# A change to a kernel

A Trainium2 kernel in Tile. Each change is traced through the code before it is run; then its result is given, and at the end why.

## The inputs

From the reference program:

~~~python
kernel_name = 'mk_decoder_postln_d4_seqx_r8_a9c818'
~~~

The reference program's inputs, by name, type and shape:

~~~text
x: float32 [16, 64, 128]
ctx_1024: float32 [16, 64, 128]
mask_BxSx1_ff1: float32 [16, 64, 1]
mask_BxS2_bk0: bool [16, 64]
mask_SxS2_bk1: bool [64, 64]
mask_Bx1xSxS2_ik1: int32 [16, 1, 64, 64]
L0_attn_Wq_w: float32 [128, 128]
L0_attn_Wq_b: float32 [128]
L0_attn_Wk_w: float32 [128, 128]
L0_attn_Wk_b: float32 [128]
L0_attn_Wv_w: float32 [128, 128]
L0_attn_Wv_b: float32 [128]
L0_attn_Wo_w: float32 [128, 128]
L0_attn_Wo_b: float32 [128]
L0_attn_Ww_w: float32 [16, 128]
L0_attn_Ww_b: float32 [16]
L0_attn_Wr_w: float32 [16, 128]
L0_attn_Wr_b: float32 [16]
L0_xattn_WQ: float32 [128, 128]
L0_xattn_bQ: float32 [128]
L0_xattn_WK: float32 [128, 128]
L0_xattn_bK: float32 [128]
L0_xattn_WV: float32 [128, 128]
L0_xattn_bV: float32 [128]
L0_xattn_WO: float32 [128, 128]
L0_xattn_bO: float32 [128]
L0_ffn_wqkv: float32 [2, 128, 1536]
L0_ffn_q_scale: float32 [2, 64]
L0_ffn_k_scale: float32 [2, 64]
L0_ffn_wo: float32 [2, 512, 128]
L0_ffn_ln_g: float32 [2, 128]
L0_ffn_ln_b: float32 [2, 128]
L0_ffn_w1: float32 [2, 128, 682]
L0_ffn_b1: float32 [2, 682]
L0_ffn_w2: float32 [2, 341, 128]
L0_ffn_b2: float32 [2, 128]
L1_attn_W_qkv: float32 [384, 128]
L1_xattn_Wq: float32 [128, 128]
L1_xattn_bq: float32 [128]
L1_xattn_Wk: float32 [128, 128]
L1_xattn_bk: float32 [128]
L1_xattn_Wv: float32 [128, 128]
L1_xattn_bv: float32 [128]
L1_xattn_Wo: float32 [128, 128]
L1_xattn_bo: float32 [128]
L1_ffn_scores: float32 [512, 8]
L1_ffn_expert_weights: float32 [512, 2]
L1_ffn_top_experts: int32 [512, 2]
L1_ffn_w1: float32 [128, 1024]
L1_ffn_w2: float32 [1024, 128]
L2_attn_W_in: float32 [128, 128]
L2_attn_b_in: float32 [128]
L2_attn_W_out: float32 [128, 128]
L2_attn_b_out: float32 [128]
L2_attn_decay: float32 []
L2_attn_mix: float32 []
L2_xattn_Wqkv: float32 [128, 384]
L2_xattn_bqkv: float32 [384]
L2_xattn_Wo: float32 [128, 128]
L2_xattn_bo: float32 [128]
L2_ffn_w_router: float32 [16, 128]
L2_ffn_gate_up_proj: float32 [16, 128, 512]
L2_ffn_down_proj: float32 [16, 256, 128]
L2_ffn_w_gate: float32 [256, 128]
L2_ffn_w_up: float32 [256, 128]
L2_ffn_w_down: float32 [128, 256]
L3_attn_W_q: float32 [128, 128]
L3_attn_W_k: float32 [128, 128]
L3_attn_W_v: float32 [128, 128]
L3_attn_W_o: float32 [128, 128]
L3_attn_b_o: float32 [128]
L3_attn_rel_emb: float32 [511, 8]
L3_xattn_Wq: float32 [128, 128]
L3_xattn_Wk: float32 [128, 128]
L3_xattn_Wv: float32 [128, 128]
L3_xattn_Wo: float32 [128, 128]
L3_ffn_Wg: float32 [8, 128]
L3_ffn_W1: float32 [8, 128, 512]
L3_ffn_b1: float32 [8, 512]
L3_ffn_W2: float32 [8, 512, 128]
L3_ffn_b2: float32 [8, 128]
~~~

## The kernel

This version passes the check below. Parts that the changes do not touch are left out, as marked.

~~~python
from contextlib import ExitStack
import numpy as np
import concourse.bacc as bacc
import concourse.bass as bass
import concourse.tile as tile
from concourse import mybir
from concourse._compat import with_exitstack
from concourse.bass_utils import run_bass_kernel_spmd
F32 = mybir.dt.float32
BF16 = mybir.dt.bfloat16
I32 = mybir.dt.int32
U8 = mybir.dt.uint8
AF = mybir.ActivationFunctionType
ALU = mybir.AluOpType
AX = mybir.AxisListType
PSUM = bass.MemoryType.PSUM
DRAM = bass.MemoryType.DRAM
P = 128
B, S, D = 16, 64, 128
N = B * S
HALF = 512
# ... lines 22 to 25 left out
class Kernel:
    def __init__(self, ctx, tc, dram, where):
        self.ctx, self.tc, self.nc, self.dram, self.where = ctx, tc, tc.nc, dram, where
        nc = self.nc
        self.keep = ctx.enter_context(tc.tile_pool(name="keep", bufs=1))
        self.xp = ctx.enter_context(tc.tile_pool(name="xp", bufs=2))
        self.lnp = ctx.enter_context(tc.tile_pool(name="lnp", bufs=2))
        self.scratch = ctx.enter_context(tc.tile_pool(name="scratch", bufs=1, space=DRAM))
        self.tiles = {}
        self.local = ExitStack()
        self.lbp = self.local.enter_context(tc.tile_pool(name="lbp", bufs=2, side="right"))
        self.early = ExitStack()
        self.lap = self.early.enter_context(tc.tile_pool(name="lap", bufs=1, side="right"))
        self.x, self.xt = [], []
        for h in range(2):
            x = self.xp.tile([P, HALF], F32, tag=f"x{h}", name=f"x_in{h}", bufs=1)
# ... lines 42 to 50 stand in the diff
        for h in range(2):
            xt = self.xp.tile([P, 4, D], F32, tag=f"xt{h}", name=f"xt_in{h}")
            nc.sync.dma_start(
                out=xt,
                in_=dram["x"][h * HALF : (h + 1) * HALF, :].rearrange("(a p) d -> p a d", p=P),
# ... lines 56 to 58 left out
        self.wide = self.keep.tile([P, wide.shape[1]], F32, tag="wide", name="wide")
        nc.sync.dma_start(
            out=self.wide, in_=bass.AP(wide.tensor, wide.offset, [[0, P], [1, wide.shape[1]]])
        )
        self.load_small()
        self.load("w1", "local", "w2", "w3", "w4", "w6")
        self.eps = self.keep.tile([P, 1], F32, tag="eps", name="eps")
        nc.gpsimd.memset(self.eps, EPS)
        self.minus = self.keep.tile([P, 1], F32, tag="minus", name="minus")
        nc.gpsimd.memset(self.minus, -0.5)
        self.expert_memory(dram["zeros"])
        self.before = self.keep.tile([P, P], BF16, tag="before", name="before")
        nc.gpsimd.tensor_copy(self.before, self.g("upper"))
        self.ones_b = self.keep.tile([P, P], BF16, tag="ones_b", name="ones_b")
        nc.gpsimd.memset(self.ones_b, 1.0)
# ... lines 74 to 80 stand in the diff
                in_=bass.AP(src.tensor, src.offset + S * j, [[0, 64], [P, 8], [1, S]]),
# ... lines 82 to 90 stand in the diff
            nc.sync.dma_start(
                out=self.kp[rows, :, :],
                in_=bass.AP(kp.tensor, kp.offset + words * j, [[0, 64], [2 * words, 8], [1, words]]),
            )
            nc.sync.dma_start(out=self.am[rows, :], in_=am)
        self.scalars = keep.tile([P, 2], F32, tag="scalars", name="scalars")
        for i, name in enumerate(("decay", "mix")):
            src = dram[name]
            nc.sync.dma_start(
                out=self.scalars[:, i : i + 1],
                in_=bass.AP(src.tensor, src.offset, [[0, P], [1, 1]]),
            )
# ... lines 103 to 110 stand in the diff
                    [P, src.shape[1]], F32, tag=pack, name=pack
                )
            self.nc.sync.dma_start(out=t, in_=src)
            self.tiles[pack] = t
    def g(self, name):
        pack, at, width = self.where[name]
        return self.tiles[pack][:, at : at + width]
    def spread(self, name):
        _, at, width = self.where[name]
        return self.wide[:, at : at + width]
    def xcat(self, t):
        return self.x[t // 8][:, (t % 8) * S : (t % 8) * S + S]
    def row(self, name):
        _, at, width = self.where[name]
        return self.rows[:, at : at + width]
# ... lines 126 to 130 left out
    def bias_rows(self, out, name):
        ones = self.g("one")[0:1, : out.shape[0]]
        self.nc.tensor.matmul(out, ones, self.row(name), start=False, stop=True)
    def base(self, bias, tag):
        if bias is None:
            return self.xt
        out = []
        for h in range(2):
            t = self.lnp.tile([P, 4, D], F32, tag=f"base{h}", name=f"base_{tag}{h}", bufs=1)
            self.nc.gpsimd.tensor_tensor(
                t, self.xt[h], self.spread(bias).unsqueeze(1).to_broadcast([P, 4, D]), ALU.add
# ... lines 142 to 144 left out
    def close(self, pool, h, y, tag):
        nc = self.nc
        stats = self.lnp.tile([P, 4, 6], F32, tag=f"stats{h}", name=f"stats_{tag}{h}")
        mv = self.lnp.tile([P, 4, 2], F32, tag=f"mv{h}", name=f"mv_{tag}{h}")
        rstd = self.lnp.tile([P, 4], F32, tag=f"rstd{h}", name=f"rstd_{tag}{h}")
        xt = self.xp.tile([P, 4, D], F32, tag=f"xt{h}", name=f"xt_{tag}{h}")
        for i in range(4):
            nc.vector.bn_stats(stats[:, i, :], y[:, i, :])
        for i in range(4):
            nc.vector.bn_aggr(mv[:, i, :], stats[:, i, :])
        nc.gpsimd.tensor_tensor(
            rstd, mv[:, :, 1], self.eps.to_broadcast([P, 4]), ALU.add
        )
        nc.gpsimd.tensor_tensor(rstd, rstd, self.minus.to_broadcast([P, 4]), ALU.pow)
        for i in range(4):
            nc.vector.tensor_scalar(
                xt[:, i, :], y[:, i, :], mv[:, i, 0:1], rstd[:, i : i + 1], ALU.subtract, ALU.mult
            )
        self.xt[h] = xt
        if tag == "tt":
            return
        ps = self.psum(pool, f"px_{tag}{h}")
        for i in range(4):
            nc.tensor.transpose(ps[:, bass.ts(i, P)], xt[:, i, :], self.g("ident"))
        x = self.xp.tile([P, HALF], F32, tag=f"x{h}", name=f"x_{tag}{h}", bufs=1)
        nc.scalar.copy(x, ps)
        self.x[h] = x
    def project(self, pool, h, w, src, tag):
        ps = pool.tile([P, 4, D], F32, tag="t", name=f"po_{tag}{h}")
        for i in range(4):
            at = h * HALF + i * P
# ... lines 176 to 186 left out
    def unit_rows(self, work, pool, t, blocks, tag):
        nc = self.nc
        for h in range(2):
            c = bass.ts(h, HALF)
            sq = work.tile([P, HALF], F32, tag="usq", name=f"usq_{tag}{h}")
            nc.scalar.activation(sq, t[:, c], AF.Square)
            ss = self.psum(pool, f"uss_{tag}{h}")
# ... lines 194 to 199 left out
    def linear_attention(self):
        nc, tc, x = self.nc, self.tc, list(self.x)
        with (
            tc.tile_pool(name="la", bufs=2) as work,
            tc.tile_pool(name="la1", bufs=1) as one,
            tc.tile_pool(name="la_t", bufs=4, space=PSUM) as pt,
            tc.tile_pool(name="la_a", bufs=1, space=PSUM) as pa,
            tc.tile_pool(name="la_o", bufs=2, space=PSUM) as po,
        ):
# ... lines 209 to 224 left out
            blk8 = self.g("blk8")
            out = None
            for gr in range(8):
# ... lines 228 to 271 left out
                am = work.tile([P, 8, P], F32, tag="am", name=f"la_am{gr}")
# ... lines 273 to 285 left out
                if gr % 4 == 3:
                    at = slice((gr // 4) * 32, (gr // 4) * 32 + 32)
                    nc.vector.tensor_tensor(att_bs[:, at, :], out, r_bs[:, at, :], ALU.mult)
            self.project_close(pt, self.g("L0a_wo"), att, "L0a_bo", "la")
    def choose(self, tag, work, pt, wr, E, top):
        nc, x = self.nc, list(self.x)
        ps = pt.tile([P, 8, E], F32, tag="t", name=f"{tag}_pl")
# ... lines 293 to 300 left out
        for k in range(top):
# ... lines 302 to 308 left out
            first = work.tile([P, 8], F32, name=f"{tag}_first{k}")
# ... lines 310 to 320 left out
    def place(self, tag, work, pt, hots, E, tiles):
# ... lines 322 to 329 left out
        nc.tensor.matmul(pp, self.before, every, start=True, stop=False)
# ... lines 331 to 349 left out
        at = work.tile([P, 8, E], F32, name=f"{tag}_at")
# ... lines 351 to 353 left out
        slots = []
        for k, hot in enumerate(hots):
            own = work.tile([P, 8, E], F32, name=f"{tag}_own{k}")
# ... lines 357 to 397 left out
        rows = one.tile([P, tiles, D], F32, name=f"{tag}_rows")
# ... lines 399 to 407 left out
                nc.tensor.transpose(ps[:, bass.ts(i, P)], rows[:, j + i, :], self.g("ident"))
# ... lines 409 to 419 left out
    def switch_ffn(self):
        nc, tc, x = self.nc, self.tc, list(self.x)
        E, T = 16, 23
        with (
            tc.tile_pool(name="sw1", bufs=1) as one,
            tc.tile_pool(name="sw", bufs=3) as work,
            tc.tile_pool(name="sw_a", bufs=2, space=PSUM) as pa,
            tc.tile_pool(name="sw_t", bufs=6, space=PSUM) as pt,
# ... lines 428 to 475 left out
                    nc.tensor.transpose(pT[:, bass.ts(f, P)], hid[:, bass.ts(f, P)], self.g("ident"))
# ... lines 477 to 513 left out
    def top2_ffn(self):
        nc, tc = self.nc, self.tc
        E, T = 8, 23
        with (
            tc.tile_pool(name="tt1", bufs=1) as one,
            tc.tile_pool(name="tt", bufs=3) as work,
            tc.tile_pool(name="tt_a", bufs=2, space=PSUM) as pa,
            tc.tile_pool(name="tt_t", bufs=6, space=PSUM) as pt,
        ):
# ... lines 523 to 537 left out
            w1, w2 = self.tt_w1, self.tt_w2.rearrange("p e c m -> p (e c m)")
            for k in range(T):
                e = nc.tensor.value_load(owner[0:1, k : k + 1], min_val=0, max_val=E - 1)
                ps = self.psum(pt, f"tt_ph{k}")
                at = bass.ds(e * HALF, HALF)
# ... lines 543 to 547 left out
                    nc.tensor.transpose(pT[:, bass.ts(f, P)], hid[:, bass.ts(f, P)], self.g("ident"))
# ... lines 549 to 593 left out
        self.sw_gu = self.moe.tile([P, 16 * HALF], F32, tag="w1", name="sw_gu")
        self.sw_dn = self.moe.tile([P, 16, 2, D], F32, tag="w2", name="sw_dn")
# ... lines 596 to 606 left out
        self.tt_w1 = self.moe.tile([P, 8 * HALF], F32, tag="w1", name="tt_w1")
        self.tt_w2 = self.moe.tile([P, 8, 4, D], F32, tag="w2", name="tt_w2")
# ... lines 609 to 617 left out
    def open_work(self):
# ... lines 619 to 621 left out
        self.wp = enter(tc.tile_pool(name="wp", bufs=2))
        self.pp = enter(tc.tile_pool(name="pp", bufs=1, space=PSUM))
    def open_moe(self, name):
        self.moe_stack = ExitStack()
        self.moe = self.moe_stack.enter_context(
            self.tc.tile_pool(name=f"moe_{name}", bufs=1, side="right")
# ... lines 628 to 630 left out
    def bank(self, shape, name, tag="t", bufs=2):
        return self.pp.tile(shape, F32, tag=tag, name=name, bufs=bufs)
    def two(self, name):
        return self.pp.tile([P, 2, HALF], F32, tag="s", name=name, bufs=3)
    def drive(self, *streams, lead=0):
        live = list(streams)
# ... lines 637 to 663 left out
    def turn(self, src, name):
        ps = self.bank([P, HALF], name)
        for i in range(4):
            self.nc.tensor.transpose(ps[:, bass.ts(i, P)], src[:, i, :], self.g("ident"))
        return ps
    def norm(self, h, y, stats, tag):
        nc = self.nc
        st, mv, rstd = stats
# ... lines 672 to 684 left out
        ps = self.turn(self.xt[h], f"px_{tag}{h}")
# ... lines 686 to 691 left out
    def whole(self, h, ps, base, tag, to="x"):
# ... lines 693 to 705 left out
    def out_bias(self, tag, has_v):
# ... lines 707 to 711 left out
        wo = self.g(f"{tag}_wo").rearrange("p (a j m) -> p a j m", a=2, j=2)
        bv = self.g(f"{tag}_bv")
        ps = self.bank([P, D], f"{tag}_bvo")
# ... lines 715 to 721 left out
    def masks(self):
        nc, keep = self.nc, self.keep
# ... lines 724 to 729 left out
        kp = self.wp.tile([P, 8, S], F32, tag="kf0", name="kp_f", bufs=1)
        am = keep.tile([P, 2, S], F32, tag="amf", name="am_f")
        kt = keep.tile([P, 8], F32, tag="ktf", name="kt_f")
# ... lines 733 to 738 left out
        nc.vector.tensor_scalar(mp, kp, -BIG, None, ALU.mult)
        ko = self.wp.tile([P, 8, S], F32, tag="kf1", name="kpT_f", bufs=1)
        nc.vector.tensor_tensor(
            ko,
            kt.unsqueeze(2).to_broadcast([P, 8, S]),
            am[:, 1, :].unsqueeze(1).to_broadcast([P, 8, S]),
# ... lines 745 to 748 left out
        for i, name in enumerate(("mask_i", "mask_iT")):
            src = self.wp.tile([P, 8, S], I32, tag=f"hs{i}", name=f"raw{i}", bufs=1)
            nc.sync.dma_start(out=src, in_=self.dram[name].rearrange("(a p) k -> p a k", p=P))
            t = keep.tile([P, 8, S], BF16, tag=f"mz{i}", name=f"mz{i}")
            nc.vector.tensor_scalar(t, src, 0.0, -BIG, ALU.is_equal, ALU.mult)
            mz.append(t)
        ca = []
        for i, name in enumerate(("causal", "causalT")):
            t = keep.tile([P, 1, S], BF16, tag=name, name=f"{name}_b")
# ... lines 758 to 760 left out
    def small(self):
        nc, keep = self.nc, self.keep
        for name, width in (("ident", P), ("sel32", 2 * S), ("sel64", 2 * S), ("delta", 4)):
            t = keep.tile([P, width], BF16, tag=f"{name}_b", name=f"{name}_b")
# ... lines 765 to 767 left out
        for h in range(2):
            for n in range(3):
                t = keep.tile([P, P], BF16, tag=f"neg{h}{n}", name=f"neg{h}{n}")
# ... lines 771 to 773 left out
    def turned_max(self, h, mx, groups, name):
        nc = self.nc
        neg = self.neg[h][self.neg_at[h] % 3]
        self.neg_at[h] += 1
        cols = neg.rearrange("p (g r) -> p g r", g=groups)
        nc.vector.tensor_copy(cols[:, :, 0:8], mx)
        nc.vector.tensor_tensor(cols[:, :, 8:16], mx, cols[:, :, 0:8], ALU.subtract)
# ... lines 781 to 793 stand in the diff
        nc = self.nc
        heads, per, wide = D // hd, 32 // hd, hd + 1
        pairs = 8 // per
        units = 4 // pairs
        width = per * S
        T = pairs * P
        wp = self.wp
        kv = self.x[h] if kv is None else kv
        qk = []
        for n, src in (("k", kv), ("q", self.x[h])):
            ps = self.bank([P, HALF], f"{tag}_p{n}{h}")
            nc.tensor.matmul(ps, self.g(f"{tag}_w{n}"), src, start=True, stop=True)
            t = wp.tile([P, HALF], F32, tag=f"{n}f{h}", name=f"{tag}_{n}{h}", bufs=1)
            if bias:
                nc.scalar.activation(t, ps, AF.Identity, bias=self.g(f"{tag}_b{n}"))
            else:
                nc.scalar.copy(t, ps)
# ... lines 811 to 817 left out
        ps = self.bank([P, 4, D], f"{tag}_pv{h}")
        for i in range(4):
            nc.tensor.matmul(ps[:, i, :], kv[:, bass.ts(i, P)], self.g(f"{tag}_wv"), start=True, stop=True)
        for j in range(2):
            r = slice(64 * j, 64 * j + 64)
            nc.gpsimd.memset(v5[r, :, :, j, hd], 1.0)
            nc.scalar.copy(
# ... lines 825 to 842 left out
        def products(u, gs, sc, still, moving, m, last):
# ... lines 844 to 850 left out
            for pr in range(pairs):
                for j in range(2):
                    for g in gs:
                        r = slice(32 * g, 32 * g + 32)
                        at = (pr * 2 + j) * S
# ... lines 856 to 865 left out
        def scores(u):
# ... lines 867 to 869 left out
            for gs in self.halves(h):
                both = self.two(f"{nm}s{gs[0]}")
                sc = {g: both[:, g % 2, :] for g in gs}
# ... lines 873 to 878 left out
        def weights(u, mT):
# ... lines 880 to 882 left out
            for gs in self.halves(h):
                e = wp.tile([P, 2, HALF], F32, tag=f"e{h}", name=f"{nm}e{gs[0]}", bufs=3)
                both = self.two(f"{nm}t{gs[0]}")
                sc = {g: both[:, g % 2, :] for g in gs}
# ... lines 887 to 902 left out
        def sums(u, es):
            nm = f"{tag}_{h}{u}"
            av = self.bank([P, HALF], f"{nm}av", "t", 2)
            for pr in range(pairs):
                for hp in range(heads // 2):
                    for par in range(2):
                        n = 2 * hp + par
                        g, i = divmod(n, per)
                        at = ((u * pairs + pr) * heads + n) * 2 * wide
# ... lines 912 to 923 left out
            ao = wp.tile([P, pairs, P], F32, tag=f"ao{h}", name=f"{nm}ao")
# ... lines 925 to 933 left out
                nc.tensor.transpose(ps[:, pr, :], ao[:, pr, :], self.g("ident"))
# ... lines 935 to 937 left out
            wo = self.g(f"{tag}_wo").rearrange("p (a j m) -> p a j m", a=2, j=2)
            po = self.bank([P, pairs, D], f"{nm}po")
# ... lines 940 to 946 left out
            own = slice(u * pairs, (u + 1) * pairs)
# ... lines 948 to 983 left out
    def relative_attention(self, h):
        nc, wp = self.nc, self.wp
# ... lines 986 to 1000 left out
        for u in range(2):
            rs = wp.tile([P, pairs, 4, width], F32, tag=f"r{h}", name=f"{tag}_rs{h}{u}", bufs=1)
            for g2 in range(2):
                gs = (2 * g2, 2 * g2 + 1)
                both = self.two(f"{tag}_r{h}{u}{g2}")
                sc = {g: both[:, g % 2, :] for g in gs}
# ... lines 1007 to 1053 left out
        for u in range(2):
# ... lines 1055 to 1062 left out
            for pr in range(pairs):
                for j in range(2):
                    first = mem[pr, 64 * j : 64 * j + 64, :]
# ... lines 1066 to 1079 left out
            for g2 in range(2):
                gs = (2 * g2, 2 * g2 + 1)
                both = self.two(f"{nm}s{g2}")
                sc = {g: both[:, g % 2, :] for g in gs}
                for pr in range(pairs):
                    for j in range(2):
                        for g in gs:
                            r = slice(32 * g, 32 * g + 32)
                            at = (pr * 2 + j) * S
# ... lines 1089 to 1105 left out
            for g in range(4):
                if g % 2 == 0:
                    both = self.two(f"{nm}pt{g}")
                ps = both[:, g % 2, :]
                for n in range(4):
                    nc.tensor.transpose(ps[:, n * P : n * P + P], ef[:, g, n * P : n * P + P], self.g("ident"))
# ... lines 1112 to 1118 left out
            for pr in range(pairs):
                for hp in range(heads // 2):
                    for j in range(2):
                        b = (u * pairs + pr) * 2 + j
                        g, ip = divmod(hp, per // 2)
                        at = pr * width + ip * P + 64 * j
# ... lines 1125 to 1137 left out
            ao = wp.tile([P, pairs, P], F32, tag=f"ao{h}", name=f"{nm}ao")
            nc.vector.tensor_tensor(
                ao.rearrange("p r (n d) -> p (r n) d", d=hd),
                flat[:, :, 0:hd],
                rc.unsqueeze(2).to_broadcast([P, n, hd]),
                ALU.mult,
            )
            ps = self.bank([P, pairs, P], f"{nm}pa")
            for pr in range(pairs):
                nc.tensor.transpose(ps[:, pr, :], ao[:, pr, :], self.g("ident"))
            aT = wp.tile([P, pairs, P], F32, tag=f"aT{h}", name=f"{nm}aT")
            nc.scalar.copy(aT, ps)
            po = self.bank([P, pairs, D], f"{nm}po")
            for pr in range(pairs):
                nc.tensor.matmul(po[:, pr, :], aT[:, pr, :], self.g(f"{tag}_wo"), start=True, stop=True)
            own = slice(u * pairs, (u + 1) * pairs)
            nc.vector.tensor_tensor(y[:, own, :], po, base[:, own, :], ALU.add)
            for pr in range(pairs):
                i = u * pairs + pr
                nc.vector.bn_stats(stats[0][:, i, 0, :], y[:, i, :])
# ... lines 1158 to 1160 left out
    def rotary_tables(self):
        nc = self.nc
        self.rot = {}
        for l in range(2):
            for n, name in enumerate(("cos", "sin")):
                to = self.lbp.tile([P, 2, S], F32, tag=f"rot{l}{n}", name=f"rot{l}{n}", bufs=1)
# ... lines 1167 to 1171 left out
    def local_rooms(self, h):
        wp, lw = self.wp, self.lbw
        def room(pool, tag, shape, name, bufs=1):
            return pool.tile(shape, F32, tag=tag, name=f"lb_{name}{h}", bufs=bufs)
        big = [P, 2, HALF]
        e = [room(wp, f"e{h}", big, f"w{i}", 3) for i in range(3)]
        flat = [P, 8 * 2 * 65]
        own = [
            {"t1": e[0], "t2": e[2], "rq": room(wp, f"q4{h}", [P, 4, 2 * P], "rq0"),
             "rk": room(wp, f"k4{h}", [P, 4, 2 * P], "rk0"), "vv": room(wp, f"v{h}", flat, "vv0")},
            {"t1": e[1], "t2": room(lw, f"t2{h}", big, "t2"), "rq": room(lw, f"rq{h}", [P, 4, 2 * P], "rq1"),
             "rk": room(lw, f"rk{h}", [P, 4, 2 * P], "rk1"), "vv": room(lw, f"vv{h}", flat, "vv1")},
# ... lines 1184 to 1192 stand in the diff
    def local_stage(self, h):
        y = self.new_y("lb", h)
        stats = self.stats_of(h, "lb")
        own = self.local_rooms(h)
        live = [self.local_unit(h, u, own[u], y, stats) for u in range(2)]
# ... lines 1198 to 1209 left out
    def local_unit(self, h, u, own, y, stats):
        hs = self.hs[h][:, u * 2 * P : (u + 1) * 2 * P]
        at = slice(2 * u, 2 * u + 2)
        xtok = self.xt[h][:, at, :]
        yield from self.local_layer(h, u, 0, own, hs, xtok)
        p3 = own["ps"].rearrange("p (b s) -> p b s", s=S)
        hs = own["hs"]
        self.nc.gpsimd.memset(hs[64:128, :, 0:1], 0.0)
        self.nc.scalar.copy(hs[0:64, :, :], p3[0:64, :, :])
        self.nc.vector.tensor_copy(hs[64:128, :, 1:S], p3[64:128, :, 0 : S - 1])
        yield
        yield from self.local_layer(
            h, u, 1, own, hs.rearrange("p b s -> p (b s)"), own["hn"], (xtok, y[:, at, :], stats[0])
        )
    def local_layer(self, h, u, l, own, hs, xtok, last=None):
        nc, wp = self.nc, self.wp
        tag = f"lb{l}"
        nm = f"{tag}_{h}{u}"
        ident = self.g("ident")
        wqkv = self.g(f"lb_wqkv{l}").rearrange("p (t m) -> p t m", t=3)
        wo = self.g(f"lb_wo{l}").rearrange("p (c m) -> p c m", m=P)
        x1, hn, hT = own["x1"], own["hn"], own["hT"]
        rT = (own["rq"], own["rk"])
# ... lines 1233 to 1255 stand in the diff
                self.rot[l, 0].unsqueeze(2).to_broadcast([P, 2, 8, 64]),
                ALU.mult,
            )
            for half in range(2):
                to = slice(32 * half, 32 * half + 32)
                of = slice(32 - 32 * half, 64 - 32 * half)
                nc.vector.tensor_tensor(
                    t2.rearrange("p t (n d) -> p t n d", d=64)[:, :, :, to],
                    both.rearrange("p t (n d) -> p t n d", d=64)[:, :, :, of],
# ... lines 1265 to 1294 stand in the diff
                        for hh in range(2):
                            r = slice(64 * hh, 64 * hh + 64)
                            t = slice((pr * 2 + j) * S, (pr * 2 + j + 1) * S)
                            o = (pr * 4 + c) * S
                            nc.tensor.matmul(
                                sc[64 * j : 64 * j + 64, hh, o : o + S],
# ... lines 1301 to 1303 left out
                                stop=close and pr == 1 and c == 3,
                            )
        sc = self.two(f"{nm}s")
        scores(sc, qT, kT, ca[0], True)
        for hh in range(2):
            nc.vector.tensor_reduce(
                mx[:, hh, :], sc[:, hh, :].rearrange("p (n k) -> p n k", k=S), AX.X, ALU.max, negate=True
# ... lines 1311 to 1313 left out
        sc = self.two(f"{nm}t")
        scores(sc, kT, qT, ca[1], False)
        for pr in range(2):
            for j in range(2):
                for hh in range(2):
                    r = slice(64 * hh, 64 * hh + 64)
                    nc.tensor.matmul(
                        sc[64 * j : 64 * j + 64, hh, pr * 256 : pr * 256 + 256],
# ... lines 1322 to 1326 left out
        e = own["t1"]
        for hh in range(2):
            nc.scalar.activation(e[:, hh, :], sc[:, hh, :], AF.Exp, scale=8.0)
        yield
        ao = own["t2"].rearrange("p r (j m) -> p r j m", j=2)
        for pr in range(2):
            av = self.two(f"{nm}av{pr}")
            for c in range(4):
                for hp in range(2):
                    for j in range(2):
                        r = slice(64 * j, 64 * j + 64)
                        o = (pr * 4 + c) * S
                        nc.tensor.matmul(
                            av[64 * hp : 64 * hp + 64, j, c * 65 : c * 65 + 65],
                            e[r, hp, o : o + S],
                            vv[r, pr, 2 * c + hp, :],
# ... lines 1343 to 1348 left out
            nc.vector.tensor_tensor(
                ao[:, pr, :, :].rearrange("p j (c d) -> p j c d", d=64),
                a4[:, :, :, 0:64],
                rc.unsqueeze(3).to_broadcast([P, 2, 4, 64]),
# ... lines 1353 to 1372 stand in the diff
        yield
# ... lines 1374 to 1392 stand in the diff
            base, x1, self.spread(f"lb_b2{l}").unsqueeze(1).to_broadcast([P, 2, D]), ALU.add
        )
        if last:
            nc.gpsimd.tensor_tensor(base, base, last[0], ALU.add)
        yield
        ps = self.bank([P, 2 * P], f"{nm}ph")
        for i in range(2):
            nc.tensor.transpose(ps[:, i * P : i * P + P], hn[:, i, :], ident)
        nc.scalar.activation(
            hT, ps, AF.Identity, bias=self.g(f"lb_lnb{l}"), scale=self.g(f"lb_lng{l}")
        )
        yield
        w1, w2, b1 = self.g(f"lb_w1{l}"), self.g(f"lb_w2{l}"), self.g(f"lb_b1{l}")
        both = self.two(f"{nm}pga")
        pb = self.bank([P, HALF], f"{nm}pb")
        W = 2 * P
        pg = [both[:, 0, 0:W], both[:, 0, W:], pb[:, 0:W]]
        pa = [both[:, 1, 0:W], both[:, 1, W:], pb[:, W:]]
        flat = own["t2"].rearrange("p t m -> p (t m)")
        hid = [flat[:, 0:W], flat[:, W : 2 * W], flat[:, 2 * W : 3 * W]]
        ge = [own["t1"][:, 0, 0:W], own["t1"][:, 0, W:], flat[:, 3 * W :]]
        for i, (at, n) in enumerate(FCH):
            nc.tensor.matmul(pg[i][:n, :], w1[:, HID + at : HID + at + n], hT, start=True, stop=True)
            nc.tensor.matmul(pa[i][:n, :], w1[:, at : at + n], hT, start=True, stop=True)
            nc.scalar.activation(ge[i][:n, :], pg[i][:n, :], AF.Gelu, bias=b1[:n, 3 + i : 4 + i])
            nc.vector.scalar_tensor_tensor(
                hid[i][:n, :], pa[i][:n, :], b1[:n, i : i + 1], ge[i][:n, :], ALU.add, ALU.mult
            )
        yield
        ps = self.bank([P, 2, D], f"{nm}py")
        for t in range(2):
            self.group(
                ps[:, t, :],
                [
                    (hid[i][:n, t * P : t * P + P], w2[:n, i * P : (i + 1) * P])
                    for i, (at, n) in enumerate(FCH)
                ],
            )
        if last:
            _, out, stats = last
            nc.vector.tensor_tensor(out, ps, base, ALU.add)
# ... lines 1434 to 1443 left out
    def sorted_ffn(self, h):
        nc, wp = self.nc, self.wp
# ... lines 1446 to 1455 left out
        w1 = self.g("sf_w1")
        w2 = self.g("sf_w2").rearrange("p (c m) -> p c m", m=P)
# ... lines 1458 to 1468 left out
        for i in range(4):
            self.group(
                acc[:, i, :], [(hid[c // 2][:, c % 2, bass.ts(i, P)], w2[:, c, :]) for c in range(8)]
# ... lines 1472 to 1474 left out
        for i in range(4):
            nc.vector.scalar_tensor_tensor(
                y[:, i, :], acc[:, i, :], self.ws[:, i : i + 1], self.xt[0][:, i, :], ALU.mult, ALU.add
            )
            nc.vector.bn_stats(stats[0][:, i, 0, :], y[:, i, :])
        self.end(h, y, stats, "sf")
        yield
    def recurrence(self, h):
        nc, wp = self.nc, self.wp
        sc = self.scalars
        x3 = self.x[h].rearrange("p (b s) -> p b s", s=S)
        inp = wp.tile([P, 8, S], F32, tag=f"kf{h}", name=f"rc_inp{h}", bufs=1)
        nc.vector.tensor_scalar(inp, x3, sc[:, 1:2], None, ALU.mult)
        nc.vector.scalar_tensor_tensor(
            inp[:, :, 1:S], x3[:, :, 0 : S - 1], self.rest, inp[:, :, 1:S], ALU.mult, ALU.add
        )
        ps = self.bank([P, HALF], f"rc_p{h}")
        self.group(ps, [(self.g("rc_win"), inp.rearrange("p b s -> p (b s)"))])
        hid = wp.tile([P, HALF], F32, tag=f"qf{h}", name=f"rc_hid{h}", bufs=1)
        nc.scalar.activation(hid, ps, AF.Relu, bias=self.g("rc_bin"))
        base = self.add_bias(h, "rc", "rc")
        yield
        st = wp.tile([P, HALF], F32, tag=f"hs{h}", name=f"rc_st{h}", bufs=1)
        nc.vector.tensor_tensor_scan(
            st, self.dec.rearrange("p b s -> p (b s)"), hid, 0.0, ALU.mult, ALU.add
        )
        po = self.bank([P, 4, D], f"rc_po{h}")
        for i in range(4):
            self.group(po[:, i, :], [(st[:, bass.ts(i, P)], self.g("rc_wout"))])
        self.whole(h, po, base, "rc")
        yield
    def prepare(self):
        nc, keep = self.nc, self.keep
        self.outs = {}
        for tag in ("xa0", "xa1"):
            self.outs[tag] = self.out_bias(tag, True)
        self.outs["rc"] = self.spread("rc_bout")
        self.outs["at3"] = self.spread("at3_bo")
# ... lines 1513 to 1522 stand in the diff
        nc.vector.tensor_tensor(self.ws, ew[:, :, 0], ew[:, :, 1], ALU.add)
# ... lines 1524 to 1529 stand in the diff
        for i in range(4):
            nc.gpsimd.tensor_scalar(
                self.rel_table[:, i, :], self.g("at3_rel"), self.g("hm8")[:, i : i + 1], 1.0,
                ALU.mult, ALU.mult,
            )
    def first(self, h):
# ... lines 1536 to 1547 left out
        yield from self.recurrence(h)
        yield from self.attention(h, "xa2", 4, 0.5, c, True, m["xa2"])
    def third(self, h):
        c = self.ctxT[:, h * HALF : (h + 1) * HALF]
        yield from self.relative_attention(h)
# ... lines 1553 to 1566 stand in the diff
        self.open_moe("sw")
        self.load("w5", "w7", "w9", "w10", "wt")
        self.load_switch()
        self.prepare_late()
        self.drive(self.second(0), self.second(1), lead=8)
        self.close_work()
        self.switch_ffn()
        self.moe_stack.close()
# ... lines 1575 to 1577 left out
        self.drive(self.third(0), self.third(1), lead=8)
        self.close_work()
        self.top2_ffn()
        self.moe_stack.close()
# ... lines 1582 to 1591 left out
def _constants():
    f = np.float32
    p = np.arange(P)
    c = {"ident": np.eye(P, dtype=f), "one": np.ones((P, P), f)}
    c["blk8"] = (p[:, None] // 8 == p[None, :] // 8).astype(f)
    for hd in (8, 4):
        c[f"hm{hd}"] = ((p % 32)[:, None] // hd == np.arange(32 // hd)[None, :]).astype(f)
    c["pos8"] = (p[:, None] % 8 == np.arange(8)[None, :]).astype(f)
    c["causal"] = np.where(np.arange(S)[None, :] > (p % S)[:, None], -BIG, 0.0).astype(f)
    c["causalT"] = np.where(np.arange(S)[None, :] < (p % S)[:, None], -BIG, 0.0).astype(f)
    for n in (32, 64):
        rows = (p % n < 16)[:, None] & ((p % 8 // 4)[:, None] == np.arange(2)[None, :])
        c[f"sel{n}"] = np.repeat(rows, S, axis=1).astype(f)
    c["delta"] = ((p % 4)[:, None] == np.arange(4)[None, :]).astype(f)
# ... lines 1606 to 1614 left out
    scale = base[None, :] ** ((t - S // 2) / f(32))[:, None]
    scale = np.concatenate([scale, scale], -1)
    sign = np.where(np.arange(d) < 32, -1.0, 1.0).astype(f)[None, :]
    cos, sin = np.cos(freqs), np.sin(freqs) * sign
    for i, (a, b) in enumerate(((cos * scale, sin * scale), (cos / scale, sin / scale))):
# ... lines 1620 to 1622 left out
def _layout(a):
    packs, where = {}, {}
    def pack(name, parts):
        at = 0
        for part, v in parts.items():
            where[part] = (name, at, v.shape[1])
            at += v.shape[1]
        packs[name] = np.ascontiguousarray(np.concatenate(list(parts.values()), axis=1))
    def rows_of(w):
        n, m = w.shape
# ... lines 1633 to 1638 left out
    def by_parity(w, hd):
        m = w.shape[1]
        out = np.zeros((D // hd // 2, 2, hd, 2, 2, m), w.dtype)
        for par in range(2):
            for j in range(2):
                out[:, j, :, par, j, :] = w.reshape(-1, 2, hd, m)[:, par]
        return out.reshape(P, 4 * m)
    def bias_by_parity(v, hd):
# ... lines 1647 to 1652 stand in the diff
    packs["xT"] = np.ascontiguousarray(a["x"].reshape(N, D).T)
    packs["ctxT"] = np.ascontiguousarray(a["ctx_1024"].reshape(N, D).T)
    cols = {
        "L0a_bq": col(a["L0_attn_Wq_b"]),
        "L0a_br": col(np.repeat(a["L0_attn_Wr_b"], 8)),
# ... lines 1658 to 1660 left out
    rows = {
# ... lines 1662 to 1665 left out
    pack(
        "w0",
# ... lines 1668 to 1676 left out
    for key, src, names in (
        ("xa0", "L0_xattn", ("WQ", "WK", "WV", "WO", "bQ", "bK", "bV", "bO")),
        ("xa1", "L1_xattn", ("Wq", "Wk", "Wv", "Wo", "bq", "bk", "bv", "bo")),
    ):
        w = [a[f"{src}_{n}"] for n in names]
        w[3] = by_parity(w[3], 8)
        pack("w1" if key == "xa0" else "w4", {f"{key}_w{n}": v for n, v in zip("qkvo", w)})
# ... lines 1684 to 1688 left out
    for l in range(2):
        wqkv = a["L0_ffn_wqkv"][l]
        parts[f"lb_wqkv{l}"] = wqkv
        wo = a["L0_ffn_wo"][l].reshape(2, 2, 2, 64, D)
        parts[f"lb_wo{l}"] = rows_of(wo.transpose(0, 2, 1, 3, 4).reshape(512, D))
# ... lines 1694 to 1743 left out
    am = a["mask_SxS2_bk1"]
# ... lines 1745 to 1752 left out
def kernel(**inputs):
# ... lines 1754 to 1756 left out
    for name, v in packs.items():
        arrays[f"in_{name}"] = v
        dram[name] = nc.dram_tensor(
# ... lines 1760 to 1766 left out
~~~

## The check

Each version is built for the chip and then run in the instruction-level simulator with its race detector on. The run must end, and the outputs must be finite and agree with the reference within bounds. A version can fail by a data race, a semaphore race, a deadlock, NaN or inf, wrong values, a read of memory that it has not written, or a refusal by the build. The simulator fills memory that was never written with NaN and refuses most reads of bytes that still belong to an earlier tile. Tile gives a tile its slot at its first write; tiles of one tag take their slots in the order in which the code first writes them, while other ready work may be reordered; a deadlock over slots is found when the kernel is built. The race detector takes semaphore waits and drains, with what follows from them, as order. Queue order serves between TensorE's matmuls and transposes, except in the row-tile case below; on another engine it does not order a compute instruction's write after an earlier compute instruction's read, whatever the distance. It also counts as data races, when nothing orders them, two engines on one PSUM bank and 32-partition quadrant, reads included; two matmuls from different row tiles of one tiling mode into one bank and quadrant; and two Pool instructions in which different Q7 cores both read or both write the same 16 partitions, the cores being counted from each operand's start partition. A wait on an engine's compute instruction covers its earlier compute instructions. Most reads of SBUF or PSUM bytes last written under another tensor's name are refused, padding included.

## Change 1, to the kernel above

~~~diff
--- before.py
+++ after.py
@@ -42,9 +42,9 @@
             nc.sync.dma_start(out=x, in_=dram["xT"][:, bass.ts(h, HALF)])
             self.x.append(x)
         self.load("cols", "w0")
-        self.load("const")
+        self.load("const", "early")
         rows = dram["rows"]
-        self.rows = self.keep.tile([1, rows.shape[1]], F32, tag="rows", name="rows")
+        self.rows = self.lap.tile([1, rows.shape[1]], F32, tag="rows", name="rows")
         nc.sync.dma_start(out=self.rows, in_=rows)
         self.ctxT = self.keep.tile([P, N], F32, tag="ctxT", name="ctxT")
         nc.sync.dma_start(out=self.ctxT, in_=dram["ctxT"])
@@ -74,7 +74,7 @@
     def load_small(self):
         nc, dram, keep = self.nc, self.dram, self.keep
         src = dram["mask_f"]
-        self.mk = keep.tile([P, 8, S], F32, tag="mk", bufs=1, name="mk")
+        self.mk = self.lap.tile([P, 8, S], F32, tag="mk", bufs=1, name="mk")
         for j in range(2):
             nc.sync.dma_start(
                 out=self.mk[64 * j : 64 * j + 64, :, :],
@@ -82,9 +82,9 @@
             )
         kp, am = dram["mask_kp"], dram["mask_am"]
         words = S // 4
-        self.kp = keep.tile([P, 8, words], I32, tag="kp", name="kp")
-        self.am = keep.tile([P, 2 * words], I32, tag="am", name="am")
-        self.kt = keep.tile([P, 2], I32, tag="kt", name="kt")
+        self.kp = self.lap.tile([P, 8, words], I32, tag="kp", name="kp")
+        self.am = self.lap.tile([P, 2 * words], I32, tag="am", name="am")
+        self.kt = self.lap.tile([P, 2], I32, tag="kt", name="kt")
         nc.sync.dma_start(out=self.kt, in_=dram["mask_kt"])
         for j in range(2):
             rows = slice(64 * j, 64 * j + 64)
@@ -103,8 +103,8 @@
     def load(self, *packs):
         for pack in packs:
             src = self.dram[pack]
-            if pack in ("w0", "w1", "w2", "local"):
-                t = (self.lap if pack == "w0" else self.lbp).tile([P, src.shape[1]], F32, tag=pack, name=pack, bufs=1)
+            if pack in ("w0", "early", "w1", "w2", "local"):
+                t = (self.lap if pack in ("w0", "early") else self.lbp).tile([P, src.shape[1]], F32, tag=pack, name=pack, bufs=1)
             else:
                 late = pack in ("w5", "w7", "w9", "w10", "wt")
                 t = (self.late if late else self.keep).tile(
@@ -781,13 +781,18 @@
         ps = self.bank([P, P], f"{name}_pm")
         nc.tensor.matmul(ps, neg, self.ident_b, start=True, stop=True)
         mT = self.wp.tile([P, 4, P], BF16, tag=f"mT{h}", name=f"{name}_mT", bufs=2)
-        nc.vector.tensor_tensor(
+        self.masked[h] = nc.vector.tensor_tensor(
             mT,
             ps.unsqueeze(1).to_broadcast([P, 4, P]),
             self.delta_b.unsqueeze(2).to_broadcast([P, 4, P]),
             ALU.mult,
         )
         return mT
+    def after(self, inst, *others):
+        info = mybir.DependencyInfo(mybir.DependencyClass.NoSync, mybir.DependencyReason.DATA)
+        for o in others:
+            if o is not None:
+                self.tc.add_manual_dep(o.ins, inst.ins.name, info, reason="order")
     def halves(self, h):
         return ((0, 1), (2, 3)) if h == 0 else ((2, 3), (0, 1))
     def attention(self, h, tag, hd, scale, kv=None, bias=False, mask=None, by_token=False, to="x"):
@@ -1184,9 +1189,11 @@
         ]
         hT = room(wp, f"qf{h}", [P, 2, 2 * P], "hT")
         hs = room(wp, f"kf{h}", [P, 2, 4, S], "hs")
+        third = room(lw, f"t3{h}", big, "t3")
         for u in range(2):
             own[u]["hT"] = hT[:, u, :]
             own[u]["hs"] = hs[:, u, :, :]
+            own[u]["t3"] = third
             own[u]["x1"] = own[u]["t1"][:, 0, 0 : 2 * D].rearrange("p (i d) -> p i d", d=D)
             own[u]["hn"] = room(lw, f"hn{h}{u}", [P, 2, D], f"hn{u}")
         return own
@@ -1233,23 +1240,22 @@
         vv = own["vv"].rearrange("p (r n d) -> p r n d", r=2, d=65)
         st = [
             self.lnp.tile(shape, F32, tag=f"{n}{h}{u}", name=f"{nm}{n}")
-            for n, shape in (("lst", [P, 2, 2, 6]), ("lmv", [P, 2, 2]), ("lrs", [P, 2]), ("lnm", [P, 2]))
+            for n, shape in (("lst", [P, 2, 6]), ("lmv", [P, 2, 2]), ("lrs", [P, 2]), ("lnm", [P, 2]))
         ]
-        for pr in range(2):
+        def rotate(pr):
             both = self.two(f"{nm}pqk{pr}")
             pv = self.bank([P, HALF], f"{nm}pv{pr}")
             for t in range(3):
-                nc.tensor.matmul(
+                mm = nc.tensor.matmul(
                     pv if t == 2 else both[:, t, :], hs[:, pr * P : pr * P + P], wqkv[:, t, :],
                     start=True, stop=True,
                 )
-            t1, t2 = own["t1"], own["t2"]
+                if pr == 1 and t < 2:
+                    self.after(mm, own["added"], self.turned[h])
+            t1, t2 = own[("t1", "t3")[pr]], own["t2"]
+            sq = [r[:, :, pr * P : pr * P + P] for r in rT]
             for t in range(2):
-                nc.scalar.activation(t2[:, t, :], both[:, t, :], AF.Square)
-            ss = wp.tile([P, 16], F32, tag=f"ss{h}{u}", name=f"{nm}ss{pr}", bufs=1)
-            nc.vector.tensor_reduce(ss, t2.rearrange("p t (n d) -> p (t n) d", d=64), AX.X, ALU.add)
-            nc.vector.tensor_scalar(ss, ss, 1e-24, None, ALU.max)
-            nc.gpsimd.tensor_tensor(ss, ss, self.minus.to_broadcast([P, 16]), ALU.pow)
+                nc.scalar.activation(sq[t], both[:, t, :].rearrange("p (c k) -> p c k", k=P), AF.Square)
             nc.vector.tensor_tensor(
                 t1.rearrange("p t (n d) -> p t n d", d=64),
                 both.rearrange("p t (n d) -> p t n d", d=64),
@@ -1265,30 +1271,52 @@
                     self.rot[l, 1][:, :, to].unsqueeze(2).to_broadcast([P, 2, 8, 32]),
                     ALU.mult,
                 )
+            ss = wp.tile([P, 2, 4, 2], F32, tag=f"ss{h}{u}", name=f"{nm}ss{pr}", bufs=2)
+            for t in range(2):
+                nc.vector.tensor_reduce(
+                    ss[:, t, :, :], sq[t].rearrange("p c (n d) -> p c n d", d=64), AX.X, ALU.add
+                )
+            ss = ss.rearrange("p t c n -> p (t c n)")
+            nc.vector.tensor_scalar(ss, ss, 1e-24, None, ALU.max)
             if l == 0 and pr == 0:
                 nc.gpsimd.memset(vv[:, :, :, 64], 1.0)
             nc.scalar.copy(vv[:, pr, :, 0:64], pv.rearrange("p (n d) -> p n d", d=64))
-            yield
+            own["added"] = nc.gpsimd.tensor_tensor(t1, t1, t2, ALU.add)
+            nc.gpsimd.tensor_tensor(ss, ss, self.minus.to_broadcast([P, 16]), ALU.pow)
             for t in range(2):
-                nc.gpsimd.tensor_tensor(t1[:, t, :], t1[:, t, :], t2[:, t, :], ALU.add)
                 r3 = t1[:, t, :].rearrange("p (n d) -> p n d", d=64)
                 nc.gpsimd.tensor_tensor(
                     r3, r3, ss[:, 8 * t : 8 * t + 8].unsqueeze(2).to_broadcast([P, 8, 64]), ALU.mult
                 )
+        def turn(pr):
+            t1 = own[("t1", "t3")[pr]]
             both = self.two(f"{nm}pT{pr}")
             for t in range(2):
                 for c in range(4):
-                    nc.tensor.transpose(both[:, t, c * P : c * P + P], t1[:, t, c * P : c * P + P], ident)
+                    last = nc.tensor.transpose(both[:, t, c * P : c * P + P], t1[:, t, c * P : c * P + P], ident)
                 nc.scalar.copy(
                     rT[t][:, :, pr * P : pr * P + P], both[:, t, :].rearrange("p (c k) -> p c k", k=P)
                 )
-            yield
+            if pr == 1:
+                self.turned[h] = last
+        rotate(0)
+        yield
+        rotate(1)
+        yield
+        turn(0)
+        yield
+        turn(1)
+        yield
         qT, kT = rT
         ca = self.mask_of["lb"]
         mx = wp.tile([P, 2, 8], F32, tag=f"mx{h}{u}", name=f"{nm}mx", bufs=1)
         def scores(sc, a, b, m, close):
             for hh in range(2):
-                nc.tensor.matmul(sc[:, hh, :], self.ident_b, m.to_broadcast([P, 8, S]), start=True, stop=False)
+                mm = nc.tensor.matmul(
+                    sc[:, hh, :], self.ident_b, m.to_broadcast([P, 8, S]), start=True, stop=False
+                )
+                if not close:
+                    self.after(mm, self.masked[h])
             for pr in range(2):
                 for c in range(4):
                     for j in range(2):
@@ -1353,20 +1381,23 @@
                 ALU.mult,
             )
             yield
+        both = self.two(f"{nm}pa")
+        oT = own["rq"].rearrange("p c k -> p (c k)").rearrange("p (r m) -> p r m", r=2)
+        for pr in range(2):
+            for i in range(4):
+                nc.tensor.transpose(
+                    both[:, pr, i * P : i * P + P], ao[:, pr, i // 2, i % 2 * P : i % 2 * P + P], ident
+                )
+            nc.scalar.copy(oT[:, pr, :], both[:, pr, :])
+        yield
         po = self.bank([P, 2, D], f"{nm}po")
         for pr in range(2):
-            ps = self.bank([P, 2, 2, P], f"{nm}pa{pr}")
-            for j in range(2):
-                for k in range(2):
-                    nc.tensor.transpose(ps[:, j, k, :], ao[:, pr, j, k * P : k * P + P], ident)
-            oT = own["rq"].rearrange("p c k -> p (c k)")[:, pr * HALF : pr * HALF + HALF]
-            oT = oT.rearrange("p (j k m) -> p j k m", j=2, k=2)
-            nc.scalar.copy(oT, ps)
             for i in range(4):
                 k, hp = divmod(i, 2)
                 for j in range(2):
+                    at = (2 * j + k) * P + 64 * hp
                     nc.tensor.matmul(
-                        po[64 * j : 64 * j + 64, pr, :], oT[:, j, k, 64 * hp : 64 * hp + 64], wo[:, i, :],
+                        po[64 * j : 64 * j + 64, pr, :], oT[:, pr, at : at + 64], wo[:, i, :],
                         start=i == 0, stop=i == 3,
                     )
         nc.vector.tensor_tensor(x1, po, xtok, ALU.add)
@@ -1374,19 +1405,16 @@
         pf = self.bank([P, 2, S], f"{nm}pf")
         for i in range(2):
             nc.tensor.matmul(pf[:, i, :], self.g("later"), x1[:, i, 64:128], start=True, stop=True)
-            nc.vector.bn_stats(st[0][:, i, 0, :], x1[:, i, 0:64])
-            nc.vector.bn_stats(st[0][:, i, 1, :], pf[:, i, :])
-            nc.vector.bn_aggr(st[1][:, i, :], st[0][:, i, :, :].rearrange("p a b -> p (a b)"))
+        nc.scalar.copy(hn[:, :, 0:64], x1[:, :, 0:64])
+        nc.scalar.copy(hn[:, :, 64:128], pf)
+        for i in range(2):
+            nc.vector.bn_stats(st[0][:, i, :], hn[:, i, :])
+            nc.vector.bn_aggr(st[1][:, i, :], st[0][:, i, :])
         self.inverse_root(st[2], st[1][:, :, 1])
         nc.vector.scalar_tensor_tensor(st[3], st[1][:, :, 0], -1.0, st[2], ALU.mult, ALU.mult)
         for i in range(2):
-            nc.vector.tensor_scalar(
-                hn[:, i, 0:64], x1[:, i, 0:64], st[1][:, i, 0:1], st[2][:, i : i + 1],
-                ALU.subtract, ALU.mult,
-            )
             nc.scalar.activation(
-                hn[:, i, 64:128], pf[:, i, :], AF.Identity,
-                bias=st[3][:, i : i + 1], scale=st[2][:, i : i + 1],
+                hn[:, i, :], hn[:, i, :], AF.Identity, bias=st[3][:, i : i + 1], scale=st[2][:, i : i + 1]
             )
         base = own["t1"][:, 1, 0 : 2 * D].rearrange("p (i d) -> p i d", d=D)
         nc.gpsimd.tensor_tensor(
@@ -1513,10 +1541,6 @@
         sc = self.scalars
         self.rest = keep.tile([P, 1], F32, tag="rest", name="rc_rest")
         nc.vector.tensor_scalar(self.rest, sc[:, 1:2], -1.0, 1.0, ALU.mult, ALU.add)
-        self.dec = keep.tile([P, 8, S], F32, tag="dec", name="rc_dec")
-        nc.gpsimd.memset(self.dec, 1.0)
-        nc.gpsimd.memset(self.dec[:, :, 0:1], 0.0)
-        nc.vector.tensor_scalar(self.dec, self.dec, sc[:, 0:1], None, ALU.mult)
         ew = keep.tile([P, 4, 2], F32, tag="ew", name="sf_ew")
         nc.sync.dma_start(out=ew, in_=self.dram["ew"].rearrange("(a p) k -> p a k", p=P))
         self.ws = keep.tile([P, 4], F32, tag="ws", name="sf_ws")
@@ -1524,6 +1548,10 @@
     def prepare_late(self):
         nc, keep = self.nc, self.keep
         self.outs["xa2"] = self.out_bias("xa2", True)
+        self.dec = self.late.tile([P, 8, S], F32, tag="dec", name="rc_dec")
+        nc.gpsimd.memset(self.dec, 1.0)
+        nc.gpsimd.memset(self.dec[:, :, 0:1], 0.0)
+        nc.vector.tensor_scalar(self.dec, self.dec, self.scalars[:, 0:1], None, ALU.mult)
         self.tt_b1 = self.exact_rows(self.dram["tt_b1"], 8 * HALF, "tt_b1")
         self.tt_b2 = self.exact_rows(self.dram["tt_b2"], 8 * D, "tt_b2")
         self.rel_table = keep.tile([P, 4, S], F32, tag="relm", name="at3_relm")
@@ -1553,14 +1581,15 @@
         yield from self.attention(h, "xa3", 8, 8.0**-0.5, c, False, self.mask_of["xa3"])
     def run(self, out):
         self.linear_attention()
-        self.early.close()
         self.open_work()
-        self.lbw = self.local.enter_context(self.tc.tile_pool(name="lbw", bufs=2, side="right"))
         self.masks()
         self.small()
+        self.early.close()
+        self.lbw = self.local.enter_context(self.tc.tile_pool(name="lbw", bufs=2, side="right"))
         self.prepare()
         self.rotary_tables()
         self.hs = [None, None]
+        self.turned, self.masked = [None, None], [None, None]
         self.drive(self.first(0), self.first(1), lead=8)
         self.local.close()
         self.late = self.ctx.enter_context(self.tc.tile_pool(name="late", bufs=1, side="right"))
@@ -1647,6 +1676,8 @@
         return by_parity(v.reshape(D, 1), hd).reshape(P, 2, 2)[:, :, 0] * 1
     const = _constants()
     local = {k: const.pop(k) for k in list(const) if k[:3] in ("cos", "sin") or k == "later"}
+    first = ("blk8", "pos8", "sel32", "sel64", "causalT", "delta")
+    pack("early", {k: const.pop(k) for k in first})
     pack("const", const)
     pack("local", local)
     packs["x"] = a["x"].reshape(N, D)
~~~

### Trace

1. Hunks in order.
- H1: loads new pack "early"; `rows` moves from `keep` to `lap`.
- H2, H3: `mk`, `kp`, `am`, `kt` move to `lap`.
- H4: "early" is allocated in `lap`.
- H5: `turned_max` records `self.masked[h]`; new `after` adds NoSync edges.
- H6: new tile `t3{h}` in `lbw`, [P,2,512] fp32, bufs=1, shared by u=0 and u=1.
- H7, H8: `lst` becomes [P,2,6]; the pr loop splits into `rotate` and `turn`; squares go into `rq`/`rk`; `ss` is [P,2,4,2], bufs=2; pr=1 uses `t3`; manual edges on matmuls.
- H9: output transposes go into one `two` tile; `oT` is re-indexed.
- H10: LN statistics come from `hn`; normalisation is in place on ScalarE.
- H11, H12: `dec` moves to `late`.
- H13: `early.close()` and the opening of `lbw` move after `small()`; `turned`, `masked` are initialised.
- H14: six constants are packed as "early".

2. Is a `lap` tile read after `early.close()`? The printed readers of the pack "early" are these. `blk8` is read in `linear_attention`. `sel32`, `sel64`, `delta` are read in `small`. `causalT` is read in `masks`, and `causal` stays in "const". All precede the close. The `masks` lines that fill `kp_f`, `am_f`, `kt_f` are left out, as are the readers of `mk`, `pos8` and the callers of `bias_rows`. `small` also names "ident", which remains in "const". The printed lines show no late reader.

3. Pool order and space. On the right side the order is `lbp`, `lap`; `lap` closes, then `lbw` opens above `lbp`, so nesting holds. New bytes per partition: `t3` is 2·512·4 = 4 KiB per h, 8 KiB in total. `keep` gives up `mk` (2 KiB), `dec` (2 KiB), `kp` (8·16·4 = 512 B), `am`, `kt`, the six constants (128+8+128+128+64+4 = 460 words, 1840 B) and `rows`. During `masks`, `wp` and `lap` now coexist while `lbw` does not. The pack widths are left out, so no total can be formed. `dec` is written in `prepare_late` after `self.late` opens and before `drive(self.second...)`, and `recurrence` is printed just above `third`; memsets and the scaling cover all of it.

4. `sq` in `rq`/`rk`. `sq[t]` = `rT[t][:, :, pr*128:pr*128+128]`, shape [P,4,128], fed from `both[:, t, :]` as (c k). Reduce with d=64 gives (c, n): column c·128+n·64 is head 2c+n. Flattened `(t c n)` gives index 8t+2c+n = 8t+head, matching `ss[:, 8t:8t+8]` against `r3` (n d) with 8 heads. `turn(pr)` later overwrites the same columns; the reduce is traced earlier on the same tile, so Tile orders that write after the read. After `turn(1)` all 256 columns hold transposed data.

5. `ss` slots. Tag `ss{h}{u}`, bufs=2: pr=0 and pr=1 each take a slot and each is last read by the Pool multiplies inside its own `rotate`. Layer 1 reuses slots whose readers were traced earlier. No wait points forward.

6. `t2` between rotations. `rotate(0)` reads `t2` in `own["added"] = ... (t1, t1, t2, add)`, and `rotate(1)` rewrites it afterwards on VectorE. This is a tracked cross-engine write-after-read on one tile. `t1` of pr=0 survives until `turn(0)` because pr=1 writes `t3`.

7. The shared `t3`. Does unit 1 overwrite it before unit 0 has transposed it? Unit u writes `t3` in its step 2 (`rotate(1)`) and reads it in step 4 (`turn(1)`). Tile orders by trace order, so the values are right only if u0's step 4 is traced before u1's step 2, that is, a lead of at least 2 steps when u0 advances first in a round. In lockstep the order would be r1(u0), r1(u1), turn1(u0): u0 would take u1's q and k, finite and wrong. The interleaving, lines 1198 to 1209, is left out. What is printed: `self.after(mm, own["added"], self.turned[h])` at pr=1 uses a record indexed by h, not by unit, written in `turn(1)`. It holds the pr=1 matmuls behind the last reader of `t3`, which is the order the staggered trace needs and would keep `both` from being held in PSUM while `t3` is busy. This fits a stagger but does not prove one. In the reverse direction, u1's `turn(1)` of layer 0 must precede u0's `rotate(1)` of layer 1; a layer has over ten yields, so any lead from 2 to about 10 satisfies both. The printed lines do not show a failure.

8. Manual edges and deadlock. Each edge starts at an already traced instruction (`added`, `turned`, `masked`) or is skipped for None, so no data cycle forms. PSUM tag "s" has 3 slots of 2 banks and "t" 2 of 1 bank, 8 banks as before. Each `both` in `rotate`, `turn` and `{nm}pa` is written and fully read within one step, before the `yield`. In `scores(..., False)`, the slot is first written behind `masked[h]`, whose inputs are the maxima of an earlier "s" tile and a "t" bank traced earlier. Slots wait only on earlier-traced readers. `po` now holds one "t" slot alone, where before `pa` needed the second. Edges from Pool and VectorE to TensorE are NoSync; real data order still comes from tracked tiles.

9. PSUM sharing in `rotate`. ScalarE Square and VectorE multiplies both read `both`, as in the earlier code; Tile's bank tracker serialises two engines on one bank of a tensor. The Trainium skill, PSUM — Partial Sum Buffer, counts read against read as a collision, so this matters, and it is covered within the one tile. `pf` is now read by ScalarE only.

10. `oT` indices. New column of transpose i is i·128 from `ao[:, pr, i//2, (i%2)*P : +P]`; `i % 2 * P` parses as (i%2)·P. So i = 2j+k, and the old `oT[:, j, k, 64hp:]` sits at (2j+k)·128+64hp = `at`. For j=1, k=0, hp=1: 320 in both. `rq` flat is 1024, r=2 gives 512 each, equal to the old `pr*HALF` slice. Each pr fills one 2 KiB bank with four full-array transposes, nothing accumulates. `po` groups: pr=0 finishes i=0..3 before pr=1 sets `start`, with j in different quadrants.

11. LN. `hn[:, :, 0:64]` from `x1` and `hn[:, :, 64:128]` from `pf` cover every byte before `bn_stats`. One 128-wide statistic gives the mean and variance of the old two halves. `st[3]` = −mean·rstd, so x·rstd + st[3] equals (x−mean)·rstd on both halves. The in-place activation has identical input and output patterns, after the tracked VectorE read. In layer 1 `xtok` is `hn`; `x1 = po + xtok` reads it before the copies overwrite it, the same tile, tracked across engines.

12. Pool neighbours. The add over all of `t1`, the pow on `ss` and the multiplies all start at partition 0 with 128 partitions, so each core keeps its own 16 partitions, the mapping in the Trainium skill, GPSIMD Engine Reference.

13. Weighing. No fault follows from the printed lines. The riskiest access is the shared `t3`, whose safety depends on the unit interleaving; the edge to `self.turned[h]` in `rotate(1)` places its fill behind the previous reader when units are staggered. Next come SBUF space and a late reader of `lap`. The forecast is a pass, with wrong values the likeliest alternative.

Verdict before the run: it passes the check (chance of passing: 62 in 100).

### Result

The version deadlocked.

~~~text
DeadlockException: Deadlock detected!
Tile at1_v0_3583 (needed by I-3584, InstMemset from kernel.py::821) is waiting for a slot of tag 'v0' of pool 'wp' (bufs=1); all of that tag's slots are held by lb_vv00_1217.
Tile at1_v1_3632 (needed by I-3633, InstMemset from kernel.py::821) is waiting for a slot of tag 'v1' of pool 'wp' (bufs=1); all of that tag's slots are held by lb_vv01_1541.
If the tiles on a line above must be live at the same time, raise bufs= for their tag or give some of them another tag.
  line 1794, in kernel: with tile.TileContext(nc) as tc:
~~~

## Trying a fix

The message says that `at1_v0` and `at1_v1` wait for the one slot of `v0` and `v1`, still held by `lb_vv00` and `lb_vv01`; so accesses of those local-layer tiles never got scheduled. The change added `add_manual_dep(o.ins, inst.ins.name, ...)` in `after`. Its first argument is the instruction that waits, its second the name of the one waited for, so the earlier `added`, `turned` and `masked` instructions wait for later matmuls. The last transpose of a `turn(1)` then waits for the first matmuls of a later `rotate(1)`. Those need that transpose's layer results, or a tag "s" slot queued behind score tiles that need them: a cycle, its exact path only likely because the interleaving is left out. A repair that keeps the edges must make `inst` wait for `o`; `after` serves all callers, whereas more `v` slots would leave the cycle.

~~~diff
--- before.py
+++ after.py
@@ -793,5 +793,5 @@
         for o in others:
             if o is not None:
-                self.tc.add_manual_dep(o.ins, inst.ins.name, info, reason="order")
+                self.tc.add_manual_dep(inst.ins, o.ins.name, info, reason="order")
     def halves(self, h):
         return ((0, 1), (2, 3)) if h == 0 else ((2, 3), (0, 1))
~~~

With the arguments exchanged, every manual edge makes the matmul being traced wait for an instruction traced before it, so the edges add no cycle, and the `v0` and `v1` holders can be released. No tile, byte or PSUM bank is added. What remains is what the deadlock may have hidden: the shared `t3` under the left-out interleaving, and a late reader of a `lap` tile. The argument order itself is read from the call's form, yet it explains the message well. Chance of passing: 86 in 100.

The patched version passed the check.

The run confirms the direction: with the two arguments exchanged the deadlock is gone and the check passes, though the patched version was not run on a chip. The patch cures the fault for the check and gives up no part of the change. The path of the cycle rested on the left-out interleaving and stays unproven, as does the need for each edge taken alone. All callers go through `after`, so no other printed place needs mending.

## Why change 1 failed

In `add_manual_dep` the first argument waits for the instruction named by the second; the passing run, which differs only in their order, bears this out. A manual edge that points back in trace order closes no cycle as long as every other wait points back too; a slot wait on a reader traced later can still close one. The kernel before the change has no such edge in its printed lines, and there unit 0's `vv` gave up its slot once it had been read for the last time. The wait for that slot is a downstream symptom, so the message's advice on bufs misses the cause.

On a chip. The build stops while the instructions are being ordered, so no program exists and nothing reaches a chip.

The trace in hindsight. Step 8 went wrong: "Each edge starts at an already traced instruction (`added`, `turned`, `masked`) or is skipped for None, so no data cycle forms." It took the first argument for the one waited for, although the call was new and no printed line confirmed the direction. The other reading could have been tested on the printed code: `local_unit` builds layer 1's `hs` from layer 0's result, `self.turned[h]` persists across layers, and tag "s" tiles are first written in code order. A reversed edge then likely blocks the stage.

"Edges from Pool and VectorE to TensorE" had the direction reversed too. So did "the slot is first written behind `masked[h]`". That slots wait on earlier-traced readers no longer rules out a deadlock, since a reader behind a reversed edge waits for a matmul traced later. Steps 7 and 13 credited the `turned` edge with placing the pr=1 matmuls behind the last reader of `t3`; as the change wrote it, it did the opposite. The shared `t3`, ranked riskiest, stands unchanged in the patched version, which passes in the simulator. The counts (460 words, 1840 B, 512 B, column 320) hold.

To carry over. When a change adds `add_manual_dep` edges, confirm which argument waits (here the first waits for the named one). Follow each edge in that direction through data flow and same-tag slot order, looking for a cycle.
